# A change to a kernel

A Trainium2 kernel in raw Bass. Each change is traced through the code before it is run; then its result is given, and at the end why.

## The inputs

The reference program's inputs, by name, type and shape:

~~~text
L0_attn_hidden_states: float32 [8, 512, 512]
L0_attn_w_q: float32 [512, 512]
L0_attn_w_kv: float32 [64, 512]
L0_attn_w_proj: float32 [512, 512]
L0_attn_b_proj: float32 [512]
L0_ffn_gate_w: float32 [32, 512]
L0_ffn_gate_bias: float32 [32]
L0_ffn_fc1_w: float32 [256, 512]
L0_ffn_fc2_w: float32 [512, 256]
L0_ffn_w1: float32 [32, 256, 256]
L0_ffn_w2: float32 [32, 256, 256]
L0_ffn_shared_up_w: float32 [1024, 512]
L0_ffn_shared_down_w: float32 [512, 1024]
~~~

## The kernel

This version passes the check below. Parts that the changes do not touch are left out, as marked.

~~~python
import numpy as np
import concourse.bass as bass
from concourse import mybir
from contextlib import ExitStack
F32 = mybir.dt.float32
F32R = mybir.dt.float32r
U32 = mybir.dt.uint32
I32 = mybir.dt.int32
ALU = mybir.AluOpType
ACT = mybir.ActivationFunctionType
AX = mybir.AxisListType
P = 128
B, S, D = 8, 512, 512
T = B * S
TB = S // P
G = T // P
KC = D // P
NH, HD = 16, 32
LAT, INTER, E = 256, 256, 32
# ... lines 20 to 32 left out
BASE = 16
# ... lines 34 to 39 left out
def at(i, per, n):
    return i * per + (BASE + n)
def three(pe, out, lhs, rhs, first, last):
    (lh, ll), (rh, rl) = lhs, rhs
    pe.matmul(out, ll, rh, start=first, stop=False)
    pe.matmul(out, lh, rl, start=False, stop=False)
    return pe.matmul(out, lh, rh, start=False, stop=last)
def front(nc, x, fc1g, bias, xnt_hi, xnt_lo, xlat, cst, weights_sb, slots_sb, pads_sb, experts_dram, sums):
    with ExitStack() as ctx:
        def sb(name, shape, dt=F32):
            return ctx.enter_context(nc.sbuf_tensor(name, shape, dt))
        def sem(name):
            return ctx.enter_context(nc.semaphore(name))
        zero = sb("f_zero", [P, LAT])
        ident = cst[:, COL["ident"]]
        wst = sb("f_wst", [P, KC, FG])
        whi = sb("f_whi", [P, KC, FG], F32R)
        wlo = sb("f_wlo", [P, KC, FG], F32R)
# ... lines 58 to 83 left out
        before = [sb(f"f_before{i}", [P, G, E]) for i in range(2)]
# ... lines 85 to 93 left out
        pt = [ctx.enter_context(nc.psum_tensor(f"f_pt{c}", [P, S], F32)) for c in range(KC)]
        pf = [ctx.enter_context(nc.psum_tensor(f"f_pf{i}", [P, S], F32)) for i in range(TB)]
# ... lines 96 to 99 left out
        whi_made, wlo_made = sem("f_whi_made"), sem("f_wlo_made")
        veps_made, half_made = sem("f_veps_made"), sem("f_half_made")
        xn_made, xnt_done = sem("f_xn_made"), sem("f_xnt_done")
        hi_made, lo_made = sem("f_hi_made"), sem("f_lo_made")
# ... lines 104 to 109 stand in the diff
        @block.sync
        def _(sp):
            sp.dma_start(wst[:, :, :], fc1g).then_inc(w_in, 16)
            sp.dma_start(bia[:, :], bias.partition_broadcast(P)).then_inc(b_in, 16)
            with sp.Fori(0, B) as b:
# ... lines 115 to 120 stand in the diff
        @block.gpsimd
        def _(pool):
            nc.gpsimd.memset(zero[:, :], 0.0).then_inc(zero_made, 1)
            pool.wait_ge(zero_made, 1)
# ... lines 125 to 129 left out
        def _(act):
            act.sem_inc(hi_made, BASE)
            act.sem_inc(xnt_saved, 16 * BASE)
# ... lines 133 to 190 left out
        def _(dve):
# ... lines 192 to 321 left out
            for g in range(G):
                last = nc.vector.max(top8[:, g, :], other[:, g, :])
            link(last)
            link(nc.vector.tensor_scalar(slots_sb[:, :, :], top8[:, :, :], -1.0, None, ALU.add))
            link(nc.vector.tensor_tensor(pad[0][:, :], start[:, :], count[:, :], ALU.add))
            link(nc.vector.tensor_scalar(pad[0][:, :], pad[0][:, :], cst[:, COL["lane"]], None, ALU.add))
            link(nc.vector.scalar_tensor_tensor(out=pad[1][:, :], in0=end[:, :], scalar=float(P), in1=pad[0][:, :],
                                                op0=ALU.mult, op1=ALU.is_le))
            link(nc.vector.scalar_tensor_tensor(out=pad[0][:, :], in0=pad[1][:, :], scalar=float(2 * SLOTS),
                                                in1=pad[0][:, :], op0=ALU.mult, op1=ALU.add))
            link(nc.vector.tensor_copy(pads_sb[:, :], pad[0][:, :]))
            link(nc.vector.tensor_tensor(owner[:, :, :], end[:, :].unsqueeze(1).broadcast_to([P, 3, E]),
                                         cst[:, COL["tile"]].unsqueeze(2).broadcast_to([P, 3, E]), ALU.is_le))
# ... lines 335 to 356 stand in the diff
    with ExitStack() as ctx:
        W = 2048
        pieces = []
        for dram, hi, lo in parts:
            n = hi.shape[1]
            for a in range(0, n, W):
                pieces.append((dram[:, a:min(n, a + W)], hi[:, a:min(n, a + W)], lo[:, a:min(n, a + W)], min(W, n - a)))
        R = 4
        stage = ctx.enter_context(nc.sbuf_tensor("w_stage", [P, R, W], F32))
        landed = [ctx.enter_context(nc.semaphore(f"w_landed{r}")) for r in range(R)]
        hi_made = ctx.enter_context(nc.semaphore("w_hi_made"))
        lo_made = ctx.enter_context(nc.semaphore("w_lo_made"))
# ... lines 369 to 385 left out
def middle(nc, x, bproj, xnt_hi, xnt_lo, xlat, wq, wkv, wproj, wup, wdown, cst, weights_sb, slots_sb, pads_sb, xs, partial):
    with ExitStack() as ctx:
        def sb(name, shape, dt=F32):
            return ctx.enter_context(nc.sbuf_tensor(name, shape, dt))
        def sem(name):
            return ctx.enter_context(nc.semaphore(name))
        def pb(name):
            return ctx.enter_context(nc.psum_tensor(name, [P, S], F32))
        ident = cst[:, COL["ident"]]
        mask = cst[:, COL["mask"]]
        tables = {"q": (cst[:, COL["cosq"]], cst[:, COL["sinq"]]), "k": (cst[:, COL["cosk"]], cst[:, COL["sink"]])}
        (wq_hi, wq_lo), (wkv_hi, wkv_lo), (up_hi, up_lo), (down_hi, down_lo) = [
            [w.rearrange("p (c n) -> p c n", c=c) for w in pair]
            for pair, c in ((wq, KC), (wkv, KC), (wup, KC), (wdown, SC))]
        xh = sb("m_xh", [P, KC, S], F32R)
        xlo = sb("m_xlo", [P, KC, S], F32R)
        kv = sb("m_kv", [P, S])
        q = sb("m_q", [P, S])
        rot = sb("m_rot", [P, S])
        qhi = sb("m_qhi", [P, S], F32R)
        qlo = sb("m_qlo", [P, S], F32R)
        qs = sb("m_qs", [96, 2, HC, S], F32R)
        ks = sb("m_ks", [96, S], F32R)
        vpad = sb("m_vpad", [P, TB, 7 * HD])
# ... lines 410 to 414 left out
        ot = sb("m_ot", [P, KC, S])
# ... lines 416 to 419 left out
        res = sb("m_res", [P, TB, D])
# ... lines 421 to 426 left out
        psO, psU = pb("m_psO"), pb("m_psU")
        psY = [pb(f"m_psY{i}") for i in range(2)]
        dve_passed, pool_passed, sp_passed = sem("m_dve_passed"), sem("m_pool_passed"), sem("m_sp_passed")
        u_done, s_done, t_done, pv_done = sem("m_u_done"), sem("m_s_done"), sem("m_t_done"), sem("m_pv_done")
        y_step, y_done, x_used = sem("m_y_step"), sem("m_y_done"), sem("m_x_used")
        qk_copied, hi_made = sem("m_qk_copied"), sem("m_hi_made")
        exp_done, relu_made, sqhi_made = sem("m_exp_done"), sem("m_relu_made"), sem("m_sqhi_made")
        ta_out, o_out = sem("m_ta_out"), sem("m_o_out")
        rot_step, rotated, lo_made, v_made = sem("m_rot_step"), sem("m_rotated"), sem("m_lo_made"), sem("m_v_made")
        s_out, inv_made, scaled, tb_out = sem("m_s_out"), sem("m_inv_made"), sem("m_scaled"), sem("m_tb_out")
        sq_made, sqlo_made, res_made, y_out = sem("m_sq_made"), sem("m_sqlo_made"), sem("m_res_made"), sem("m_y_out")
        vpad_clear = sem("m_vpad_clear")
        xh_in, xlo_in, bp_in, res_in = sem("m_xh_in"), sem("m_xlo_in"), sem("m_bp_in"), sem("m_res_in")
        qs_in = [sem(f"m_qs_in{u}") for u in range(2)]
        saved = sem("m_saved")
        row_in = [sem(f"m_row_in{u}") for u in range(2)]
        idx_made = [sem(f"m_idx_made{u}") for u in range(2)]
        sent = [sem(f"m_sent{u}") for u in range(2)]
        empty_made, tail_sent, pads_sent = sem("m_empty_made"), sem("m_tail_sent"), sem("m_pads_sent")
# ... lines 446 to 452 stand in the diff
                sp.dma_start(xh[:, :, :].bitcast(F32),
# ... lines 454 to 480 stand in the diff
            pool.wait_ge(empty_made, 1)
            nc.gpsimd.tensor_copy(empty[:, ROW - 1:ROW].bitcast(U32), cst[:, COL["spare"]]).then_inc(empty_made, 1)
            pool.wait_ge(empty_made, 2)
            pool.dma_start(xs[FULL_TILES * P:SLOTS, :].rearrange("(a p) r -> p a r", p=P),
                           empty[:, :].unsqueeze(1).broadcast_to([P, E, ROW])).then_inc(tail_sent, 16)
            pool.wait_ge(tail_sent, 16)
            for e in range(E):
                pool.indirect_dma_start(out=xs, out_offset=bass.IndirectOffsetOnAxis(ap=pads_sb[:, e:e + 1], axis=0),
# ... lines 489 to 491 left out
            with pool.Fori(0, G // 2) as i:
                for u in range(2):
# ... lines 494 to 496 left out
                    nc.gpsimd.tensor_copy(row[u][:, ROW - 1:ROW].bitcast(U32),
                                          cst[:, bass.ds(i * 2 + (COL["token"].start + u), 1)]).then_inc(idx_made[u], 1)
                    nc.gpsimd.tensor_copy(idx[u][:, :].unsqueeze(1),
                                          slots_sb[:, bass.ds(i * 2 + u, 1), :]).then_inc(idx_made[u], 1)
                for u in range(2):
                    pool.wait_ge(row_in[u], i * 16 + 16)
                    pool.wait_ge(idx_made[u], i * 3 + 3)
                    pool.sem_inc(pool_passed, 1)
                    for k in range(TOPK):
                        pool.indirect_dma_start(out=xs, out_offset=bass.IndirectOffsetOnAxis(ap=idx[u][:, k:k + 1], axis=0),
                                                in_=row[u][:, :], in_offset=None).then_inc(sent[u], 16)
                for u in range(2):
# ... lines 509 to 534 stand in the diff
                    if i == ROWS[0]:
                        act.wait_ge(inv_made, at(b, NH, h - 1))
                    cols = sc[:, h % 2, SPC[i]:SPC[i] + (i + 1) * P]
                    nc.scalar.activation(cols, cols, ACT.Exp, bias=low[:, h % 2, i:i + 1], scale=-1.0,
                                         accum_out=total[:, h % 2, i:i + 1]).then_inc(exp_done, 1)
                def ta(h, c):
                    act.wait_ge(t_done, at(b, 3 * NH, 3 * h + (1 if c == 0 else 3)))
                    if c == 0:
                        act.wait_ge(pv_done, at(b, NH, h - 1))
                        nc.scalar.activation(pt[:, h % 2, 0:512], psT[0][:, :], ACT.Copy).then_inc(ta_out, 1)
                    else:
                        nc.scalar.activation(pt[:, h % 2, 1024:1280], psT[0][:, 0:256], ACT.Copy).then_inc(ta_out, 1)
                def shared(s):
                    act.wait_ge(u_done, at(b, NU, U_AT[f"up{s}"] + 1))
                    act.wait_ge(sq_made, at(b, NH, s))
                    act.wait_ge(sqhi_made, at(b, NH, s))
                    nc.scalar.activation(relu[:, :], psU[:, 0:SHALF], ACT.Relu).then_inc(relu_made, 1)
                    act.wait_ge(relu_made, at(b, NH, s + 1))
# ... lines 553 to 616 stand in the diff
                    if i == ROWS[0]:
                        dve.wait_ge(t_done, at(b, 3 * NH, 3 * (h - 1)))
                        dve.wait_ge(exp_done, at(b, NH * TB, TB * (h - 1)))
                        dve.wait_ge(scaled, at(b, NH, h - 1))
                    n = (i + 1) * P
                    dve.sem_inc(dve_passed, 1)
                    nc.vector.tensor_tensor_reduce(out=sc[:, h % 2, SPC[i]:SPC[i] + n], in0=psS[k % 2][:, 0:n],
                                                   in1=mask[:, S - n:S], scale=1.0, scalar=3.0e38, op0=ALU.add,
                                                   op1=ALU.min, accum_out=low[:, h % 2, i:i + 1]).then_inc(s_out, 1)
                def scale(h):
                    dve.wait_ge(exp_done, at(b, NH * TB, TB * (h + 1)))
                    nc.vector.reciprocal(inv[:, h % 2, :], total[:, h % 2, :]).then_inc(inv_made, 1)
                    dve.wait_ge(inv_made, at(b, NH, h + 1))
                    for i in range(TB):
                        cols = sc[:, h % 2, SPC[i]:SPC[i] + (i + 1) * P]
                        last = nc.vector.tensor_scalar(cols, cols, inv[:, h % 2, i:i + 1], None, ALU.mult)
                    last.then_inc(scaled, 1)
# ... lines 634 to 637 left out
                def shared(s):
# ... lines 639 to 642 left out
                    dve.wait_ge(sqhi_made, at(b, NH, s + 1))
                    dve.wait_ge(y_step, at(b, NH, s - 1))
                    nc.vector.tensor_tensor(sqlo[:, s % 2, :], sq[:, :], sqhi[:, s % 2, :].bitcast(F32),
                                            ALU.subtract).then_inc(sqlo_made, 1)
                def add_result(k):
                    dve.wait_ge(y_done, at(b, 4, k + 1))
                    if k < 2:
                        dve.wait_ge(res_made, at(b, 1, 1))
                    else:
                        dve.wait_ge(y_out, at(b, 4, k - 1))
                    for i in range(2):
                        r_ = res[:, 2 * (k % 2) + i, :]
# ... lines 655 to 685 stand in the diff
                        nc.vector.tensor_tensor(res[:, :, :], res[:, :, :], bp[:, :].unsqueeze(1).broadcast_to([P, TB, D]),
# ... lines 687 to 723 stand in the diff
                    mm.then_inc(u_done, 1)
                def down(s):
                    pe.wait_ge(sqhi_made, at(b, NH, s + 1))
                    pe.wait_ge(sqlo_made, at(b, NH, s + 1))
                    if s % 8 == 0:
                        pe.wait_ge(y_out, at(b, 4, s // 8))
                    for i in range(2):
                        tok = slice(i * P, (i + 1) * P)
                        mm = three(pe, psY[i][:, :], (sqhi[:, s % 2, tok], sqlo[:, s % 2, tok]),
                                   (down_hi[:, s % 8, :], down_lo[:, s % 8, :]), s % 8 == 0, s % 8 == 7)
                    mm.then_inc(y_step, 1)
                    if s % 8 == 7:
                        pe.wait_ge(y_step, at(b, NH, s + 1))
                        pe.sem_inc(y_done, 1)
                def scores(h, i):
                    k = h * TB + ROWS.index(i)
                    c = h // HC
# ... lines 741 to 748 stand in the diff
                              start=True, stop=True).then_inc(s_done, 1)
                def transposes(h, g):
                    if g == 0:
                        pe.wait_ge(scaled, at(b, NH, h + 1))
                        pe.wait_ge(ta_out, at(b, 2 * NH, 2 * h))
                        todo = [(0, 0, i) for i in range(4)]
                    elif g == 1:
                        pe.wait_ge(tb_out, at(b, NH, h))
                        todo = [(1, 1, i) for i in range(1, 4)] + [(1, 3, 3)]
                    else:
                        pe.wait_ge(ta_out, at(b, 2 * NH, 2 * h + 1))
                        todo = [(0, 2, i) for i in range(2, 4)]
                    for bank, j, i in todo:
                        first, query = PTC[j]
                        to = (first + i * P - query) % 512
                        mm = pe.transpose(psT[bank][:, to:to + P], sc[:, h % 2, SPC[i] + j * P:SPC[i] + (j + 1) * P], ident)
                    mm.then_inc(t_done, 1)
                def values(h):
# ... lines 767 to 773 stand in the diff
                        elif j == 1:
                            pe.wait_ge(tb_out, at(b, NH, h + 1))
                        elif j == 2:
                            pe.wait_ge(ta_out, at(b, 2 * NH, 2 * h + 2))
                        first, query = PTC[j]
                        place = (HC - 1 - h % HC) * HD
                        mm = pe.matmul(psO[:, query:S], vpad[:, j, place:place + P],
# ... lines 781 to 829 stand in the diff
    with ExitStack() as ctx:
        def sb(name, shape, dt=F32):
            return ctx.enter_context(nc.sbuf_tensor(name, shape, dt))
        def sem(name):
            return ctx.enter_context(nc.semaphore(name))
        def pb(name):
            return ctx.enter_context(nc.psum_tensor(name, [P, S], F32))
        ident = cst[:, COL["ident"]]
        W = LC * INTER
        w1_sb = sb("e_w1", [P, E * W])
        w2_sb = sb("e_w2", [P, E * W])
        table = sb("e_table", [1, 3 * P], I32)
# ... lines 842 to 846 left out
        psX, psH, psT, psY = ([pb(f"e_ps{n}{u}") for u in range(2)] for n in "XHTY")
        w_in = [sem("e_w1_in"), sem("e_w2_in")]
        table_in = sem("e_table_in")
        passed = sem("e_passed")
        row_in = [sem(f"e_row_in{u}") for u in range(NR)]
        x_turned, h_done, h_turned, y_done = sem("e_x_turned"), sem("e_h_done"), sem("e_h_turned"), sem("e_y_done")
        xt_made, ht_made, relu_made, y_made = sem("e_xt_made"), sem("e_ht_made"), sem("e_relu_made"), sem("e_y_made")
        added = [sem(f"e_added{u}") for u in range(2)]
        block = ctx.enter_context(nc.Block())
        def program(eng, stages):
            for s in range(NR):
                for lag, step in stages:
                    if s >= lag:
                        step(0, s - lag)
            with eng.Fori(1, SLOT_TILES // NR) as i:
                for s in range(NR):
                    for lag, step in stages:
                        step(i, s - lag)
            for s in range(max(lag for lag, _ in stages)):
                for lag, step in stages:
                    if s < lag:
                        step(SLOT_TILES // NR, s - lag)
# ... lines 869 to 923 left out
        def _(pool):
            def add(i, u):
# ... lines 926 to 929 left out
                pool.indirect_dma_start(out=sums[u % 2],
                                        out_offset=bass.IndirectOffsetOnAxis(ap=row[u % NR][:, ROW - 1:ROW].bitcast(U32), axis=0),
                                        in_=y[u % NY][:, :], in_offset=None, compute_op=ALU.add).then_inc(added[u % 2], 16)
            program(pool, ((0, add),))
# ... lines 934 to 936 left out
        def _(pe):
            for s_ in (x_turned, h_done, h_turned, y_done):
                pe.sem_inc(s_, BASE)
            pe.wait_ge(table_in, 16)
            def turn_x(i, u):
                pe.wait_ge(row_in[u % NR], i * 16 + (16 if u >= 0 else 0))
                pe.wait_ge(xt_made, num(i, u, -1))
# ... lines 944 to 951 stand in the diff
                    mm = pe.matmul(out[u % 2][:, 0:INTER], lhs[u % 2][:, c * P:(c + 1) * P],
                                   w[:, bass.ds(e * W + c * INTER, INTER)], start=(c == 0), stop=(c == LC - 1))
                mm.then_inc(done, 1)
            def hidden(i, u):
                if first(i, u, 1):
                    pe.wait_ge(w_in[0], 64)
                product(i, u, w1_sb, psH, xt, relu_made, xt_made, h_done)
            def turn_h(i, u):
                pe.wait_ge(relu_made, num(i, u, 1))
                pe.wait_ge(ht_made, num(i, u, -1))
                for c in range(IC):
                    mm = pe.transpose(psT[u % 2][:, c * P:(c + 1) * P], relu[u % 2][:, c * P:(c + 1) * P], ident)
                mm.then_inc(h_turned, 1)
            def result(i, u):
# ... lines 966 to 972 stand in the diff
        def sb(name, shape, dt=F32):
            return ctx.enter_context(nc.sbuf_tensor(name, shape, dt))
        def sem(name):
            return ctx.enter_context(nc.semaphore(name))
        ident = cst[:, COL["ident"]]
# ... lines 978 to 981 left out
        part = [sb(f"c_part{u}", [P, D]) for u in range(R)]
        psT, psO = ([ctx.enter_context(nc.psum_tensor(f"c_ps{n}{u}", [P, S], F32)) for u in range(2)] for n in "TO")
        w_in = sem("c_w_in")
        sums_in, part_in, saved = ([sem(f"c_{n}{u}") for u in range(R)] for n in ("sums_in", "part_in", "saved"))
# ... lines 986 to 1025 left out
        def _(pe):
# ... lines 1027 to 1029 left out
            with pe.Fori(0, G // R) as i:
                for u in range(R):
                    pe.wait_ge(y_made, at(i, R, u + 1))
                    pe.wait_ge(yt_made, at(i, R, u - 1))
                    for c in range(LC):
                        mm = pe.transpose(psT[u % 2][:, c * P:(c + 1) * P], y[u % 2][:, c * P:(c + 1) * P], ident)
# ... lines 1036 to 1038 left out
                    for c in range(LC):
                        mm = pe.matmul(psO[u % 2][:, :], yt[u % 2][:, c * P:(c + 1) * P], w[:, c, :],
                                       start=(c == 0), stop=(c == LC - 1))
                    mm.then_inc(done, 1)
def constant_table():
# ... lines 1044 to 1053 left out
    base = ((np.arange(0, HD, 2, dtype=f) + f(0.4 * HD)) / f(1.4 * HD)).astype(f)
    xs = (base[None] ** ((t - S // 2) / f(128))[:, None]).astype(f)
    d = p % HD
    cos, sin, xs = (np.asarray(a[:, d % (HD // 2)].T, np.float64) for a in (np.cos(freqs.astype(np.float64)), np.sin(freqs.astype(np.float64)), xs))
    sign = np.where(d < HD // 2, -1.0, 1.0)[:, None]
    w = float(f(HD ** -0.5))
    c[:, COL["cosq"]], c[:, COL["sinq"]] = -w * cos * xs, -w * sign * sin * xs
    c[:, COL["cosk"]], c[:, COL["sink"]] = w * cos / xs, w * sign * sin / xs
    c[:, COL["token"]] = np.arange(G)[None] * P + p[:, None]
    c[:, COL["earlier"]] = np.tril(np.ones((NG, NG)), -1).reshape(1, -1)
    c[:, COL["tile"]] = np.arange(3)[None] + 3 * p[:, None]
    c[:, COL["lane"]] = p[:, None]
# ... lines 1066 to 1073 stand in the diff
    sums = [nc.dram_tensor(f"sums{u}", (T + SPARE, LAT), F32, kind="Internal").ap() for u in range(2)]
    partial = nc.dram_tensor("partial", (T, D), F32, kind="Internal").ap()
    with ExitStack() as ctx:
        cst = ctx.enter_context(nc.sbuf_tensor("cst", [P, NCONST], F32))
        with ExitStack() as inner:
            def sb(name, shape, dt=F32):
                return inner.enter_context(nc.sbuf_tensor(name, shape, dt))
# ... lines 1081 to 1083 left out
            with nc.semaphore("cst_in") as cst_in, nc.Block() as block:
# ... lines 1085 to 1093 left out
            with nc.semaphore("proj_in") as proj_in, nc.Block() as block:
# ... lines 1095 to 1108 left out
def kernel(L0_attn_hidden_states, L0_attn_w_q, L0_attn_w_kv, L0_attn_w_proj, L0_attn_b_proj, L0_ffn_gate_w,
# ... lines 1110 to 1115 left out
    kv = a(L0_attn_w_kv)
# ... lines 1117 to 1137 left out
~~~

## The check

Each version is built for the chip and then run in the instruction-level simulator with its race detector on. The run must end, and the outputs must be finite and agree with the reference within bounds. A version can fail by a data race, a semaphore race, a deadlock, NaN or inf, wrong values, a read of memory that it has not written, or a refusal by the build. The simulator fills memory that was never written with NaN and refuses most reads of bytes that still belong to an earlier tile.

## Change 1, to the kernel above

~~~diff
--- before.py
+++ after.py
@@ -104,6 +104,7 @@
         fc_done, xl_made, lg_made = sem("f_fc_done"), sem("f_xl_made"), sem("f_lg_made")
         xnt_saved, xl_saved = sem("f_xnt_saved"), sem("f_xl_saved")
         exp_made, picked_made, counted = sem("f_exp_made"), sem("f_picked_made"), sem("f_counted")
+        copied = sem("f_copied")
         zero_made, zeroed = sem("f_zero_made"), sem("f_zeroed")
         ones_made, expert_made, expert_saved = sem("f_ones_made"), sem("f_expert_made"), sem("f_expert_saved")
         block = ctx.enter_context(nc.Block())
@@ -115,6 +116,10 @@
                 for i in range(TB):
                     sp.wait_ge(xn_made, at(b, TB, i + 1 - TB))
                     sp.dma_start(xt[:, i, :], x[bass.ds(b * S + i * P, P), :]).then_inc(x_in[i], 16)
+            sp.wait_ge(xnt_saved, 16 * (BASE + 2 * B))
+            sp.dma_start(xnt_hi[B], xnt_hi[0]).then_inc(copied, 16)
+            sp.dma_start(xnt_lo[B], xnt_lo[0]).then_inc(copied, 16)
+            sp.wait_ge(copied, 32)
             sp.wait_ge(expert_made, 1)
             sp.dma_start(experts_dram.rearrange("(p q) -> p q", p=P), expert_i[:, :]).then_inc(expert_saved, 16)
             sp.wait_ge(expert_saved, 16)
@@ -335,22 +340,24 @@
             link(nc.vector.tensor_reduce(expert_f[:, :], owner[:, :, :], AX.X, ALU.add))
             link(nc.vector.tensor_scalar(expert_f[:, :], expert_f[:, :], float(E - 1), None, ALU.min))
             nc.vector.tensor_copy(expert_i[:, :], expert_f[:, :]).then_inc(expert_made, 1)
-LEAD = 2
-NSLOT = NH + LEAD + 1
+NSLOT = NH + 1
 HC = NH // KC
 SHALF = S // 2
 ROWS = [3, 2, 1, 0]
 SPC = [0, 128, 384, 768]
 NSP = 10 * P
 PTC = {0: (0, 0), 1: (512, 128), 3: (896, 384), 2: (1024, 256)}
-U_ORDER = ["kv", "q0"]
-for _s in range(NSLOT):
-    if _s < NH:
-        U_ORDER.append(f"up{_s}")
-    if _s == 1:
-        U_ORDER.append("vt")
-    if _s % HC == 0 and 0 < _s < NH:
-        U_ORDER.append(f"q{_s // HC}")
+def q_slot(n):
+    return n * HC - 3
+Q_AT = {q_slot(n): n for n in range(1, KC)}
+U_ORDER = []
+for _s in range(NH):
+    U_ORDER.append(f"up{_s}")
+    if _s in Q_AT:
+        U_ORDER.append(f"q{Q_AT[_s]}")
+U_ORDER += ["kv", "q0", "vt"]
+QK_AT = {"q1": 0, "q2": 1, "q3": 2, "kv": 3, "q0": 4}
+NQK = len(QK_AT)
 NU = len(U_ORDER)
 U_AT = {n: k for k, n in enumerate(U_ORDER)}
 def split_weights(nc, parts):
@@ -446,7 +453,9 @@
         block = ctx.enter_context(nc.Block())
         NQ = HC * 3 * 16
         def stacked(b, c):
-            return b * (2 * NQ) + (16 * BASE + NQ * (c // 2 + 1))
+            return b * (2 * NQ) + (16 * BASE + NQ * (c // 2 + c % 2))
+        def before(b, c):
+            return (b, c - 1) if c else (b - 1, KC - 1)
         @block.sync
         def _(sp):
             def load_batch(b):
@@ -454,27 +463,34 @@
                              xnt_hi[bass.ds(b, 1)].rearrange("a p c s -> (a p) c s")).then_inc(xh_in, 16)
                 sp.dma_start(xlo[:, :, :].bitcast(F32),
                              xnt_lo[bass.ds(b, 1)].rearrange("a p c s -> (a p) c s")).then_inc(xlo_in, 16)
-            for s_ in (*qs_in,):
-                sp.sem_inc(s_, 16 * BASE)
+            def stack(b, c, turn):
+                sp.wait_ge(hi_made, at(turn, NQK, QK_AT[f"q{c}"] + 1))
+                sp.sem_inc(sp_passed, 1)
+                sp.wait_ge(lo_made, at(turn, NQK, QK_AT[f"q{c}"] + 1))
+                sp.sem_inc(sp_passed, 1)
+                sp.wait_ge(s_done, at(b, NH * TB, HC * TB * (c - 1)))
+                for j in range(HC):
+                    part = slice(j * HD, (j + 1) * HD)
+                    for k, src in enumerate((qhi, qhi, qlo)):
+                        sp.dma_start(qs[k * HD:(k + 1) * HD, c % 2, j, :].bitcast(F32),
+                                     src[part, :].bitcast(F32)).then_inc(qs_in[c % 2], 16)
+            sp.sem_inc(qs_in[0], 16 * BASE - NQ)
+            sp.sem_inc(qs_in[1], 16 * BASE)
             sp.dma_start(bp[:, :], bproj.partition_broadcast(P)).then_inc(bp_in, 16)
+            load_batch(0)
+            stack(0, 0, -1)
             with sp.Fori(0, B) as b:
-                sp.wait_ge(x_used, at(b, 1, 0))
-                load_batch(b)
-                for n in range(KC):
-                    sp.wait_ge(hi_made, at(b, KC + 1, n + 2))
-                    sp.sem_inc(sp_passed, 1)
-                    sp.wait_ge(lo_made, at(b, KC + 1, n + 2))
-                    sp.sem_inc(sp_passed, 1)
-                    sp.wait_ge(s_done, at(b, NH * TB, HC * TB * (n - 1)))
-                    for j in range(HC):
-                        part = slice(j * HD, (j + 1) * HD)
-                        for k, src in enumerate((qhi, qhi, qlo)):
-                            sp.dma_start(qs[k * HD:(k + 1) * HD, n % 2, j, :].bitcast(F32),
-                                         src[part, :].bitcast(F32)).then_inc(qs_in[n % 2], 16)
-                    if n == 0:
-                        sp.wait_ge(saved, b * 16 + 16 * BASE)
-                        sp.dma_start(res[:, :, :], x[bass.ds(b * S, S), :].rearrange("(i p) d -> p i d", p=P)
-                                     ).then_inc(res_in, 16)
+                stack(b, 1, b)
+                sp.wait_ge(saved, b * 16 + 16 * BASE)
+                sp.dma_start(res[:, :, :], x[bass.ds(b * S, S), :].rearrange("(i p) d -> p i d", p=P)
+                             ).then_inc(res_in, 16)
+                stack(b, 2, b)
+                stack(b, 3, b)
+                sp.wait_ge(x_used, at(b, 1, 1))
+                load_batch(b + 1)
+                stack(b + 1, 0, b)
+            for landed, value in ((qs_in[0], stacked(B, 0)), (xh_in, 16 * (B + 1)), (xlo_in, 16 * (B + 1))):
+                sp.wait_ge(landed, value)
         @block.gpsimd
         def _(pool):
             nc.gpsimd.memset(empty[:, :], 0.0).then_inc(empty_made, 1)
@@ -509,26 +525,33 @@
                     pool.wait_ge(sent[u], i * (16 * TOPK) + 16 * TOPK)
         @block.scalar
         def _(act):
-            for s_ in (qk_copied, hi_made, exp_done, relu_made, sqhi_made, ta_out, o_out):
+            for s_ in (exp_done, relu_made, sqhi_made, ta_out, o_out):
                 act.sem_inc(s_, BASE)
+            act.sem_inc(qk_copied, BASE - 2)
+            act.sem_inc(hi_made, BASE - 2)
             act.sem_inc(saved, 16 * BASE)
+            def copy_out(b, name):
+                act.wait_ge(u_done, at(b, NU, U_AT[name] + 1))
+                if name == "kv":
+                    act.wait_ge(v_made, at(b, 1, 0))
+                    act.wait_ge(lo_made, at(b, NQK, QK_AT["kv"] + 1 - NQK))
+                else:
+                    act.wait_ge(lo_made, at(b, NQK, QK_AT[name] if name in ("q2", "q3") else 0 if name == "q1" else QK_AT["q3"] + 1))
+                nc.scalar.activation((kv if name == "kv" else q)[:, :], psU[:, :], ACT.Copy).then_inc(qk_copied, 1)
+            def high(b, name):
+                act.wait_ge(rotated, at(b, NQK, QK_AT[name] + 1))
+                if name == "kv":
+                    act.wait_ge(s_done, at(b, NH * TB, NH * TB))
+                    nc.scalar.activation(ks[:, :], kv[0:96, :], ACT.Copy).then_inc(hi_made, 1)
+                else:
+                    c = int(name[1:])
+                    bb, cc = before(b if c else b + 1, c)
+                    act.wait_ge(qs_in[cc % 2], stacked(bb, cc))
+                    nc.scalar.activation(qhi[:, :], q[:, :], ACT.Copy).then_inc(hi_made, 1)
+            for name in ("kv", "q0"):
+                copy_out(-1, name)
+                high(-1, name)
             with act.Fori(0, B) as b:
-                def copy_out(n):
-                    act.wait_ge(u_done, at(b, NU, U_AT["kv" if n == 0 else f"q{n - 1}"] + 1))
-                    if n == 0:
-                        act.wait_ge(v_made, at(b, 1, 0))
-                        act.wait_ge(lo_made, at(b, KC + 1, 0))
-                    else:
-                        act.wait_ge(lo_made, at(b, KC + 1, n if n > 1 else 0))
-                    nc.scalar.activation((kv if n == 0 else q)[:, :], psU[:, :], ACT.Copy).then_inc(qk_copied, 1)
-                def high(n):
-                    act.wait_ge(rotated, at(b, KC + 1, n + 1))
-                    if n == 0:
-                        act.wait_ge(s_done, at(b, NH * TB, 0))
-                        nc.scalar.activation(ks[:, :], kv[0:96, :], ACT.Copy).then_inc(hi_made, 1)
-                    else:
-                        act.wait_ge(qs_in[n % 2], stacked(b, n - 2))
-                        nc.scalar.activation(qhi[:, :], q[:, :], ACT.Copy).then_inc(hi_made, 1)
                 def exps(h, i):
                     k = h * TB + ROWS.index(i)
                     act.wait_ge(s_out, at(b, NH * TB, k + 1))
@@ -553,64 +576,80 @@
                     act.wait_ge(y_step, at(b, NH, s - 1))
                     nc.scalar.activation(sqhi[:, s % 2, :], relu[:, :], ACT.Square).then_inc(sqhi_made, 1)
                 for s in range(NSLOT):
-                    h, t = s - LEAD, s - LEAD - 1
-                    if s == 0:
-                        copy_out(0)
-                        copy_out(1)
-                        high(0)
-                        high(1)
-                    if 0 <= h < NH:
+                    t = s - 1
+                    if s - 1 in Q_AT:
+                        copy_out(b, f"q{Q_AT[s - 1]}")
+                    if s < NH:
                         for i in ROWS[:3]:
-                            exps(h, i)
-                    if 0 <= t < NH:
+                            exps(s, i)
+                    if s - 2 in Q_AT:
+                        high(b, f"q{Q_AT[s - 2]}")
+                    if t >= 0:
                         ta(t, 0)
-                    if 0 <= h < NH:
-                        exps(h, ROWS[3])
                     if s < NH:
+                        exps(s, ROWS[3])
                         shared(s)
-                    if 0 <= t < NH:
+                    if t >= 0:
                         ta(t, 2)
-                    if 0 < s < NH and s % HC == 0:
-                        copy_out(s // HC + 1)
-                        high(s // HC + 1)
-                    if 0 <= t < NH and t % HC == HC - 1:
+                    if t >= 0 and t % HC == HC - 1:
                         act.wait_ge(pv_done, at(b, NH, t + 1))
                         act.wait_ge(y_done, at(b, 4, 0))
                         nc.scalar.activation(ot[:, t // HC, :], psO[:, :], ACT.Copy).then_inc(o_out, 1)
+                for name in ("kv", "q0"):
+                    copy_out(b, name)
+                    high(b, name)
                 act.wait_ge(y_out, at(b, 4, 4))
                 act.dma_start(partial[bass.ds(b * S, S), :].rearrange("(i p) d -> p i d", p=P),
                               res[:, :, :]).then_inc(saved, 16)
             act.wait_ge(saved, 16 * (BASE + B))
         @block.vector
         def _(dve):
-            for s_ in (rot_step, rotated, lo_made, v_made, s_out, inv_made, scaled, tb_out, sq_made, sqlo_made,
+            dve.sem_inc(rot_step, BASE - 2 * 3)
+            dve.sem_inc(rotated, BASE - 2)
+            dve.sem_inc(lo_made, BASE - 2)
+            dve.sem_inc(v_made, BASE - 1)
+            for s_ in (s_out, inv_made, scaled, tb_out, sq_made, sqlo_made,
                        res_made, y_out):
                 dve.sem_inc(s_, BASE)
             nc.vector.memset(vpad[:, :, :], 0.0).then_inc(vpad_clear, 1)
             dve.wait_ge(vpad_clear, 1)
+            def rotate(b, name):
+                n = QK_AT[name]
+                x_ = kv[0:96, :] if name == "kv" else q[:, :]
+                r_ = rot[0:96, :] if name == "kv" else rot[:, :]
+                cos, sin = (a[0:96, :] if name == "kv" else a for a in tables["k" if name == "kv" else "q"])
+                dve.wait_ge(qk_copied, at(b, NQK, n + 1))
+                dve.wait_ge(rotated, at(b, NQK, n))
+                dve.sem_inc(dve_passed, 1)
+                nc.vector.stream_shuffle(r_, x_, [(i + HD // 2) % HD for i in range(HD)]).then_inc(rot_step, 1)
+                dve.wait_ge(rot_step, at(b, 3 * NQK, 3 * n + 1))
+                nc.vector.tensor_tensor(x_, x_, cos, ALU.mult).then_inc(rot_step, 1)
+                nc.vector.tensor_tensor(r_, r_, sin, ALU.mult).then_inc(rot_step, 1)
+                dve.wait_ge(rot_step, at(b, 3 * NQK, 3 * n + 3))
+                nc.vector.tensor_tensor(x_, x_, r_, ALU.add).then_inc(rotated, 1)
+            def low_part(b, name):
+                dve.wait_ge(hi_made, at(b, NQK, QK_AT[name] + 1))
+                dve.wait_ge(rotated, at(b, NQK, QK_AT[name] + 1))
+                if name == "kv":
+                    nc.vector.tensor_tensor(ks[HD:2 * HD, :], kv[HD:2 * HD, :], ks[HD:2 * HD, :].bitcast(F32),
+                                            ALU.subtract).then_inc(lo_made, 1)
+                else:
+                    c = int(name[1:])
+                    bb, cc = before(b if c else b + 1, c)
+                    dve.wait_ge(qs_in[cc % 2], stacked(bb, cc))
+                    nc.vector.tensor_tensor(qlo[:, :], q[:, :], qhi[:, :].bitcast(F32), ALU.subtract).then_inc(lo_made, 1)
+            def place_values(b):
+                dve.wait_ge(u_done, at(b, NU, U_AT["vt"] + 1))
+                dve.wait_ge(pv_done, at(b, NH, NH))
+                nc.vector.tensor_copy(vpad[:, :, 3 * HD:4 * HD],
+                                      psU[:, :].rearrange("p (t n) -> p t n", n=P)[:, :, 3 * HD:4 * HD]
+                                      ).then_inc(v_made, 1)
+            for name in ("kv", "q0"):
+                rotate(-1, name)
+            for name in ("kv", "q0"):
+                low_part(-1, name)
+            place_values(-1)
             with dve.Fori(0, B) as b:
-                def rotate(n):
-                    x_ = kv[0:96, :] if n == 0 else q[:, :]
-                    r_ = rot[0:96, :] if n == 0 else rot[:, :]
-                    cos, sin = (a[0:96, :] if n == 0 else a for a in tables["k" if n == 0 else "q"])
-                    dve.wait_ge(qk_copied, at(b, KC + 1, n + 1))
-                    dve.wait_ge(rotated, at(b, KC + 1, n))
-                    dve.sem_inc(dve_passed, 1)
-                    nc.vector.stream_shuffle(r_, x_, [(i + HD // 2) % HD for i in range(HD)]).then_inc(rot_step, 1)
-                    dve.wait_ge(rot_step, at(b, 3 * (KC + 1), 3 * n + 1))
-                    nc.vector.tensor_tensor(x_, x_, cos, ALU.mult).then_inc(rot_step, 1)
-                    nc.vector.tensor_tensor(r_, r_, sin, ALU.mult).then_inc(rot_step, 1)
-                    dve.wait_ge(rot_step, at(b, 3 * (KC + 1), 3 * n + 3))
-                    nc.vector.tensor_tensor(x_, x_, r_, ALU.add).then_inc(rotated, 1)
-                def low_part(n):
-                    dve.wait_ge(hi_made, at(b, KC + 1, n + 1))
-                    dve.wait_ge(rotated, at(b, KC + 1, n + 1))
-                    if n == 0:
-                        nc.vector.tensor_tensor(ks[HD:2 * HD, :], kv[HD:2 * HD, :], ks[HD:2 * HD, :].bitcast(F32),
-                                                ALU.subtract).then_inc(lo_made, 1)
-                    else:
-                        dve.wait_ge(qs_in[n % 2], stacked(b, n - 2))
-                        nc.vector.tensor_tensor(qlo[:, :], q[:, :], qhi[:, :].bitcast(F32), ALU.subtract).then_inc(lo_made, 1)
                 def mask_and_min(h, i):
                     k = h * TB + ROWS.index(i)
                     dve.wait_ge(s_done, at(b, NH * TB, k + 1))
@@ -655,31 +694,19 @@
                         last = nc.vector.tensor_tensor(r_, psY[i][:, :], r_, ALU.add)
                     last.then_inc(y_out, 1)
                 for s in range(NSLOT):
-                    h, t = s - LEAD, s - LEAD - 1
-                    if s == 0:
-                        rotate(0)
-                        rotate(1)
-                        low_part(0)
-                        low_part(1)
-                    if s == 1:
-                        dve.wait_ge(u_done, at(b, NU, U_AT["vt"] + 1))
-                        dve.wait_ge(pv_done, at(b, NH, 0))
-                        nc.vector.tensor_copy(vpad[:, :, 3 * HD:4 * HD],
-                                              psU[:, :].rearrange("p (t n) -> p t n", n=P)[:, :, 3 * HD:4 * HD]
-                                              ).then_inc(v_made, 1)
-                    if 0 <= h < NH:
+                    t = s - 1
+                    if s < NH:
                         for i in ROWS:
-                            mask_and_min(h, i)
-                    if 0 <= t < NH:
+                            mask_and_min(s, i)
+                    if t >= 0:
                         tb(t)
+                    if s - 2 in Q_AT:
+                        low_part(b, f"q{Q_AT[s - 2]}")
                     if s < NH:
                         shared(s)
-                    if 0 < s < NH and s % HC == 0:
-                        rotate(s // HC + 1)
-                    if 0 <= h < NH:
-                        scale(h)
-                    if 0 < s < NH and s % HC == 0:
-                        low_part(s // HC + 1)
+                        scale(s)
+                    if s - 1 in Q_AT:
+                        rotate(b, f"q{Q_AT[s - 1]}")
                     if s == 4:
                         dve.wait_ge(res_in, b * 16 + 16)
                         dve.wait_ge(bp_in, 16)
@@ -687,37 +714,54 @@
                                                 ALU.add).then_inc(res_made, 1)
                     if s in (8, 16):
                         add_result(s // 8 - 1)
+                rotate(b, "kv")
+                low_part(b, "kv")
                 add_result(2)
+                rotate(b, "q0")
+                low_part(b, "q0")
+                place_values(b)
                 add_result(3)
         @block.tensor
         def _(pe):
-            for s_ in (u_done, s_done, t_done, pv_done, y_step, y_done, x_used):
+            for s_ in (s_done, t_done, pv_done, y_step, y_done, x_used):
                 pe.sem_inc(s_, BASE)
+            pe.sem_inc(u_done, BASE - 3)
             pe.wait_ge(vpad_clear, 1)
+            def bank_free(b, name):
+                k = U_AT[name]
+                last, back = (U_ORDER[k - 1], 0) if k else (U_ORDER[-1], 1)
+                if last.startswith("up"):
+                    pe.wait_ge(relu_made, at(b, NH, int(last[2:]) + 1))
+                elif last == "vt":
+                    pe.wait_ge(v_made, at(b, 1, 1 - back))
+                else:
+                    pe.wait_ge(qk_copied, at(b, NQK, QK_AT[last] + 1))
+            def project(b, name, whi, wlo):
+                bank_free(b, name)
+                if name == "kv":
+                    pe.wait_ge(xh_in, b * 16 + 32)
+                    pe.wait_ge(xlo_in, b * 16 + 32)
+                for c in range(KC):
+                    mm = three(pe, psU[:, :], (whi[:, c, :], wlo[:, c, :]), (xh[:, c, :], xlo[:, c, :]),
+                               c == 0, c == KC - 1)
+                mm.then_inc(u_done, 1)
+            def queries(b, n):
+                cols = slice(n * P, (n + 1) * P)
+                project(b, f"q{n}", wq_hi[:, :, cols], wq_lo[:, :, cols])
+            def turn_values(b):
+                bank_free(b, "vt")
+                pe.wait_ge(rotated, at(b, NQK, QK_AT["kv"] + 1))
+                for i in range(TB):
+                    mm = pe.transpose(psU[:, i * P:(i + 1) * P], kv[:, i * P:(i + 1) * P], ident)
+                mm.then_inc(u_done, 1)
+            project(-1, "kv", wkv_hi, wkv_lo)
+            queries(-1, 0)
+            turn_values(-1)
             with pe.Fori(0, B) as b:
-                def bank_free(name):
-                    k = U_AT[name]
-                    last, back = (U_ORDER[k - 1], 0) if k else (U_ORDER[-1], 1)
-                    if last.startswith("up"):
-                        pe.wait_ge(relu_made, at(b, NH, int(last[2:]) + 1 - back * NH))
-                    elif last == "vt":
-                        pe.wait_ge(v_made, at(b, 1, 1 - back))
-                    else:
-                        n = 0 if last == "kv" else int(last[1:]) + 1
-                        pe.wait_ge(qk_copied, at(b, KC + 1, n + 1 - back * (KC + 1)))
-                def project(name, whi, wlo):
-                    bank_free(name)
-                    for c in range(KC):
-                        mm = three(pe, psU[:, :], (whi[:, c, :], wlo[:, c, :]), (xh[:, c, :], xlo[:, c, :]),
-                                   c == 0, c == KC - 1)
-                    mm.then_inc(u_done, 1)
-                def queries(n):
-                    cols = slice(n * P, (n + 1) * P)
-                    project(f"q{n}", wq_hi[:, :, cols], wq_lo[:, :, cols])
                 def up(s):
                     tok = slice(s // 8 * SHALF, (s // 8 + 1) * SHALF)
                     cols = slice(s % 8 * P, (s % 8 + 1) * P)
-                    bank_free(f"up{s}")
+                    bank_free(b, f"up{s}")
                     for c in range(KC):
                         mm = three(pe, psU[:, 0:SHALF], (up_hi[:, c, cols], up_lo[:, c, cols]),
                                    (xh[:, c, tok], xlo[:, c, tok]), c == 0, c == KC - 1)
@@ -741,8 +785,8 @@
                     if i == ROWS[0]:
                         pe.wait_ge(qs_in[c % 2], stacked(b, c))
                         if h == 0:
-                            pe.wait_ge(lo_made, at(b, KC + 1, 1))
-                            pe.wait_ge(hi_made, at(b, KC + 1, 1))
+                            pe.wait_ge(lo_made, at(b, NQK, 0))
+                            pe.wait_ge(hi_made, at(b, NQK, 0))
                     pe.wait_ge(s_out, at(b, NH * TB, k - 1))
                     n = max((i + 1) * P, 2 * P)
                     pe.matmul(psS[k % 2][:, 0:n], qs[:, c % 2, h % HC, i * P:(i + 1) * P], ks[:, 0:n],
@@ -767,7 +811,7 @@
                     if h % HC == 0:
                         pe.wait_ge(o_out, at(b, KC, h // HC))
                     if h == 0:
-                        pe.wait_ge(v_made, at(b, 1, 1))
+                        pe.wait_ge(v_made, at(b, 1, 0))
                     for j in (0, 1, 3, 2):
                         if j == 0:
                             pe.wait_ge(ta_out, at(b, 2 * NH, 2 * h + 1))
@@ -781,49 +825,42 @@
                                        pt[:, h % 2, first:first + S - query],
                                        start=(h % HC == 0 and j == 0), stop=(h % HC == HC - 1 and j == 2))
                     mm.then_inc(pv_done, 1)
+                def attention_result(k):
+                    pe.wait_ge(y_out, at(b, 4, k + 2))
+                    for i in range(2):
+                        tok = slice((2 * k + i) * P, (2 * k + i + 1) * P)
+                        for c in range(KC):
+                            mm = pe.matmul(psY[i][:, :], ot[:, c, tok], wproj[:, c, :], start=(c == 0), stop=(c == KC - 1))
+                    mm.then_inc(y_done, 1)
                 for s in range(NSLOT):
-                    h, t = s - LEAD, s - LEAD - 1
-                    if s == 0:
-                        pe.wait_ge(xh_in, b * 16 + 16)
-                        pe.wait_ge(xlo_in, b * 16 + 16)
-                        project("kv", wkv_hi, wkv_lo)
-                        queries(0)
-                    if 0 <= h < NH:
-                        scores(h, ROWS[0])
-                        scores(h, ROWS[1])
-                    if 1 <= s <= NH:
+                    t = s - 1
+                    if s < NH:
+                        scores(s, ROWS[0])
+                        scores(s, ROWS[1])
+                    if s >= 1:
                         down(s - 1)
-                    if 0 <= h < NH:
-                        scores(h, ROWS[2])
-                        scores(h, ROWS[3])
-                    if 0 <= t < NH:
+                    if s < NH:
+                        scores(s, ROWS[2])
+                        scores(s, ROWS[3])
+                    if t >= 0:
                         transposes(t, 0)
                         transposes(t, 1)
                     if s < NH:
                         up(s)
-                    if 0 <= t < NH:
+                    if t >= 0:
                         transposes(t, 2)
                         values(t)
                     if s == NH - 1:
-                        pe.wait_ge(u_done, at(b, NU, NU))
+                        pe.wait_ge(u_done, at(b, NU, U_AT[f"up{s}"] + 1))
                         pe.sem_inc(x_used, 1)
-                    if s == 1:
-                        bank_free("vt")
-                        pe.wait_ge(rotated, at(b, KC + 1, 1))
-                        for i in range(TB):
-                            mm = pe.transpose(psU[:, i * P:(i + 1) * P], kv[:, i * P:(i + 1) * P], ident)
-                        mm.then_inc(u_done, 1)
-                    if 0 < s < NH and s % HC == 0:
-                        queries(s // HC)
+                    if s in Q_AT:
+                        queries(b, Q_AT[s])
+                project(b, "kv", wkv_hi, wkv_lo)
                 pe.wait_ge(o_out, at(b, KC, KC))
-                for k in range(2):
-                    pe.wait_ge(y_out, at(b, 4, k + 2))
-                    for i in range(2):
-                        tile_ = 2 * k + i
-                        for c in range(KC):
-                            mm = pe.matmul(psY[i][:, :], ot[:, c, tile_ * P:(tile_ + 1) * P],
-                                           wproj[:, c, :], start=(c == 0), stop=(c == KC - 1))
-                    mm.then_inc(y_done, 1)
+                attention_result(0)
+                queries(b, 0)
+                attention_result(1)
+                turn_values(b)
 NR = 8
 NY = 4
 def experts(nc, w1, w2, cst, experts_dram, xs, sums):
@@ -944,8 +981,11 @@
                 for c in range(LC):
                     mm = pe.transpose(psX[u % 2][:, c * P:(c + 1) * P], row[u % NR][:, c * P:(c + 1) * P], ident)
                 mm.then_inc(x_turned, 1)
+            expert = {}
+            def load_expert(i, u):
+                expert[u % NR] = pe.value_load(table[0:1, bass.ds(i * NR + u, 1)], min_val=0, max_val=E - 1)
             def product(i, u, w, out, lhs, out_free, lhs_made, done):
-                e = pe.value_load(table[0:1, bass.ds(i * NR + u, 1)], min_val=0, max_val=E - 1)
+                e = expert[u % NR]
                 pe.wait_ge(lhs_made, num(i, u, 1))
                 pe.wait_ge(out_free, num(i, u, -1))
                 for c in range(LC):
@@ -966,7 +1006,7 @@
                 if first(i, u, 1):
                     pe.wait_ge(w_in[1], 64)
                 product(i, u, w2_sb, psY, ht, y_made, ht_made, y_done)
-            program(pe, ((0, turn_x), (1, hidden), (2, turn_h), (3, result)))
+            program(pe, ((1, load_expert), (3, load_expert), (0, turn_x), (1, hidden), (2, turn_h), (3, result)))
 def combine(nc, fc2, cst, sums, partial, out):
     R = 4
     with ExitStack() as ctx:
@@ -1066,8 +1106,8 @@
     c[:, COL["spare"]] = T + p[:, None]
     return c
 def build(nc, x, w_fc1_gate, gate_bias, wq, wkv, wproj, bproj, wup, wdown, w1, w2, wfc2, consts, out):
-    xnt_hi = nc.dram_tensor("xnt_hi", (B, P, KC, S), F32, kind="Internal").ap()
-    xnt_lo = nc.dram_tensor("xnt_lo", (B, P, KC, S), F32, kind="Internal").ap()
+    xnt_hi = nc.dram_tensor("xnt_hi", (B + 1, P, KC, S), F32, kind="Internal").ap()
+    xnt_lo = nc.dram_tensor("xnt_lo", (B + 1, P, KC, S), F32, kind="Internal").ap()
     xlat = nc.dram_tensor("xlat", (T, LAT), F32, kind="Internal").ap()
     slot_rows = nc.dram_tensor("slot_rows", (SLOTS, ROW), F32, kind="Internal").ap()
     experts_dram = nc.dram_tensor("tile_experts", (3 * P,), I32, kind="Internal").ap()
~~~

### Trace

1. The diff in order.
 - Front: semaphore `copied`; SP copies `xnt_hi[0]`, `xnt_lo[0]` to index B.
 - Constants: `LEAD` gone, NSLOT=17, new `U_ORDER`, `QK_AT`, NQK=5.
 - SP: `stacked`, `before`, `stack`; `load_batch(b + 1)` at the end of a trip.
 - ACT, DVE, PE: kv, q0 and vt of batch b+1 made in the tail of b, with a prologue at b=-1. Touched: `kv`, `q`, `rot`, `qhi`, `qlo`, `qs`, `ks`, `vpad`, psU, psY.
 - Experts: `value_load` moved to a `load_expert` stage.
 - Build: xnt tensors with B+1 entries.

2. Front copy. Does anything write index 8 before the last load? `load_batch(b + 1)` at b=7 reads index 8, inside B+1=9. SP waits `xnt_saved` ≥ 16*(16+16)=512. The start is 256; two saves a batch over 8 batches add 256. The saving lines are left out, but the total fits hi and lo once each. Two copies share `copied`, and the wait asks for the full 32. The Trainium skill's DMA page says that only the full count shows landed data; 32 is the full count of both. Middle then reads finite bytes.

3. Order of psU. q_slot gives 1, 5, 9. U_ORDER is up0, up1, q1, up2..up5, q2, up6..up9, q3, up10..up15, kv, q0, vt: NU=22, U_AT kv=19, q0=20, vt=21. PE issues queries after up(s) in slots 1, 5, 9, then kv, q0, vt: the same order. `u_done` starts at 13; kv at b=-1 needs -22+16+20=14, q0 15, vt 16. At b=0 up0 makes 17 = at(0,22,1). Counts agree.

4. `bank_free`. Prologue kv: `relu_made` ≥ -16+16+16=16, ACT's start value. q0: `qk_copied` ≥ -5+16+4=15 (start 14, plus the kv copy). vt: 16. up0 of b=0: `v_made` ≥ 16, which is start 15 plus `place_values(-1)`. up2: `qk_copied` ≥ 17 after q1. up10 waits for q3's copy, 19; tail kv waits for relu 32; tail vt waits for 21. Each overwrite of psU follows its predecessor's read.

5. xh and xlo. PE in the prologue waits `xh_in` ≥ 16, one load. Tail of b=0: 32, and `load_batch(1)` follows `x_used` ≥ 17. Does any reader of the old xh remain? q1, q2, q3 come before up15, and PE waits `u_done` for up15 before `sem_inc(x_used, 1)`. Matmuls complete in program order on the Trainium skill's TensorE page. Closed. Last trip: SP's final wait of 16*9=144 matches nine loads.

6. rotate counts. `rot_step` starts at 10; kv at b=-1 waits 16+10-15=11, then 13; q0 waits 14, 16. `rotated` starts at 14, giving 15 and 16. At b=0 q1 waits `rotated` 16 and `rot_step` 17. DVE order q1, q2, q3, kv, q0 equals `QK_AT`. Every read after write inside `rotate` has its wait.

7. q buffers. copy_out q1 waits `lo_made` at(b,5,0), q0 of the previous tail; q2 waits 1, q3 waits 2, q0 waits 3. `lo_made` implies that `high` has read q, since low waits `hi_made`. kv copy waits at(b,5,-1), the last kv low part, and `v_made` 16+b, the last vt. At b=-1 these are 10 and 15, against starts of 14 and 15. Is kv read by PE and overwritten early? `v_made` follows vt's `u_done`, so no.

8. qs. NQ=192. `qs_in[0]` starts at 256-192=64 and reaches 256 after stack(0,0) = stacked(0,0). c=2: 448 = 256+192. stack(1,0): 640 = stacked(1,0). `qs_in[1]`: 256, 448 at c=1, 640 at c=3; stacked(0,3)=256+384=640. Batch 1, c=1: 640+192=832, right. Prologue `before(0,0)` is (-1,3): 256, the start.
 Overwrite of qs: stack(b,1) waits for all scores of b-1; stack(b,2) for 16 scores of b; stack(b,3) for 32; stack(b+1,0) for 64(b+1), that is heads 0 to 11 of b. Heads 12 to 15 read the other half. stack(0,0) waits 0, which is harmless: nothing has been read yet.
 Could later increments meet an earlier wait on the same semaphore? Scores on which each stack waits already required the previous full count of that half. qhi is rewritten only after `qs_in` of the preceding stack, and so is qlo.

9. ks and vpad. Tail `high(b, "kv")` waits `s_done` at(b,64,64), all scores of b. DVE subtracts after `hi_made`. Scores of head 0 next wait `lo_made` and `hi_made` at(b,5,0), covering kv and q0. `place_values(b)` waits pv_done at(b,16,16); values(0) of b+1 waits `v_made` 16+b+1. All ordered.

10. Does the new timing close a cycle? Take slot 3. PE: scores(3), down(2), transposes(2,0..1), up(3), transposes(2,2), values(2). ACT: three exps, high q1 (rotated by DVE at the end of slot 2), ta(2,0), exp, shared(3), ta(2,2). DVE: masks(3), tb(2), low q1, shared(3), scale(3). tb(2) needs transposes that wait on earlier ta/tb and scale(2); low needs ACT's high, which needs no slot 3 work of DVE beyond the masks. Rotation of q1 in slot 2 needs ACT's copy at its slot 2 start, from PE's slot 1. No loop. For q2: low in slot 7, stack(b,2) before scores(8). q3: low in slot 11, before scores(12).

11. SP between stacks waits `saved` of b-1, issued by ACT before its trip b, then loads res; DVE asks for `res_in` in slot 4, after q1 low in slot 3. No loop. x_used comes from PE's slot 15, after stack(b,3), which needs only q3 and 32 scores.

12. Tail. PE: kv, o_out wait, attention 0 (y_out 2), q0, attention 1 (y_out 3), vt. DVE: add_result(1) in slot 16, rotate and low kv, add_result(2) (y_done 3), rotate and low q0, place, add_result(3). ACT: kv copy and high, q0 copy and high, then y_out 4. kv high needs the kv rotation and finished scores. q0 high needs stacked(b,3), which SP has issued. Attention 1 waits for add_result(2), which does not need q0. vt needs the q0 copy and kv rotation. The chain advances. psY has a y_out wait before each overwrite; down(0) of b+1 asks for all four.

13. Two-slot sc reuse: masks(h) wait on t_done 3(h-1), exp and scaled of h-2, unchanged and still met in PE slot h-1. pt by ta waits for pv_done h-1. The body of tb is left out; it is not altered.

14. Experts. Slot s loads keys (s-1)%8 and (s-3)%8, then hidden and result use those same keys; the keys differ. The guard `s >= lag` and the epilogue guard match those of the users. Table index is i*8+u as before, after `table_in`. Live registers rise to two expert values.

15. Names: the local `before` function in middle does not meet front's list. SBUF in middle does not grow; front gains one semaphore.

16. Weighing: no fault found. The riskiest new access is the overwrite of xh/xlo and ks for batch b+1 inside trip b; `sp.wait_ge(x_used, at(b, 1, 1))` and `act.wait_ge(s_done, at(b, NH * TB, NH * TB))` close it. Residual doubt lies in left-out lines such as the xnt saves. The forecast is a pass.

Verdict before the run: it passes the check (chance of passing: 85 in 100).

### Result

The version passed the check.

## Why change 1 passed

A near version failed with a data race:

~~~text
RaceCondition: Single-core race (core 0)
WRITE(e_table) without proper synchronization with prior op WRITE(m_qs) that updates m_qs_in0 to 3248, but this WRITE only waited on m_qs_in0 >= 3136. Both are SDMA packets (numbered per (queue, engine) ring, over the whole run, in the order their producers registered them): prior is packets on HWDGE queue of SP (qSPDynamicHW) engines 0,1,2,3,4,5,6,7,8,9,10,11,12,13,14,15 (#462 on engine 0); current is packets on HWDGE queue of SP (qSPDynamicHW) engines 0 (#468 on engine 0): same ring (engine 0), but no packet from #462 up to (not including) #468 carries DMB or WB, and a bit on the later packe [cut]
[cut]
~~~

From that version to this one:

~~~diff
--- before.py
+++ after.py
@@ -490,4 +490,6 @@
                 load_batch(b + 1)
                 stack(b + 1, 0, b)
+            for landed, value in ((qs_in[0], stacked(B, 0)), (xh_in, 16 * (B + 1)), (xlo_in, 16 * (B + 1))):
+                sp.wait_ge(landed, value)
         @block.gpsimd
         def _(pool):
~~~

The weakest place is the end of middle. In the last trip, b=7, SP runs `stack(b + 1, 0, b)`, so twelve DMAs write `qs` for a batch 8 that has no scores. No consumer waits for them: the highest other wait on `qs_in[0]` is `stacked(7, 2)` = 2688 + 256 + 192 = 3136. The twelve DMAs carry it to `stacked(B, 0)` = 3072 + 256 = 3328.

The near version lacks `for landed, value in ((qs_in[0], stacked(B, 0)), ...)` with its `sp.wait_ge(landed, value)`. Its message fits exactly: the write of `e_table` had only `m_qs_in0 >= 3136` behind it, while an earlier `m_qs` write raises it to 3248, the seventh of the twelve. `e_table` likely takes bytes that middle's `qs` freed; the addresses are not printed. Both are packets on SP's HWDGE queue. The message says that sharing a ring orders nothing here, and the Trainium skill's DMA page agrees: the same engine or queue does not order two DMAs, only the full completion count does.

The added wait for 3328 covers all twelve before SP leaves the block. The `xh_in` and `xlo_in` values of 144 are already demanded by PE's `project(b, "kv", ...)` at b=7 (7·16 + 32 = 144), so the `qs_in[0]` wait is the one the message shows to be needed.

On a chip. No chip run of this version is shown, and a pass in the simulator leaves that open.

The trace in hindsight. The forecast was right, but the trace did not reach the riskiest spot. Step 8 recounts `qs_in` correctly for ordinary trips (256, 448, 640, 832) and stops before the last `stack(b + 1, 0, b)`, whose twelve writes no score reads. Step 5 notes SP's final 144 for `xh_in` only; the deciding 3328 on `qs_in[0]` appears nowhere. Step 16 names xh/xlo and ks as riskiest, while the near run points to qs against the next phase's memory. Step 2 rested on left-out `xnt_saved` increments and step 13 on the unprinted body of tb; the pass settles both doubts for the simulator only.

To carry over. When a loop is changed to prefetch for the next trip, find the last trip's prefetch that nothing consumes, and check that its full completion count is waited for before its SBUF is freed to a later phase. A shared DMA queue does not supply that order.
